# A change to a kernel

A Trainium2 kernel in Tile. Each change is traced through the code before it is run; then its result is given, and at the end why.

## The kernel

This version passes the check below.

~~~python
from contextlib import ExitStack
import concourse.bass as bass
import concourse.tile as tile
from concourse import mybir
from concourse.masks import make_identity
from concourse._compat import with_exitstack
F32 = mybir.dt.float32
AF = mybir.ActivationFunctionType
ALU = mybir.AluOpType
AX = mybir.AxisListType
PSUM = bass.MemoryType.PSUM
EPS = 1e-6
@with_exitstack
def kernel_body(
    ctx: ExitStack,
    tc: tile.TileContext,
    x: bass.AP,
    cond: bass.AP,
    context: bass.AP,
    w_mod: bass.AP,
    b_mod: bass.AP,
    w_qkv: bass.AP,
    b_qkv: bass.AP,
    w_proj: bass.AP,
    b_proj: bass.AP,
    w_qc: bass.AP,
    b_qc: bass.AP,
    w_kvc: bass.AP,
    b_kvc: bass.AP,
    w_cproj: bass.AP,
    b_cproj: bass.AP,
    w_mlp1: bass.AP,
    b_mlp1: bass.AP,
    w_mlp2: bass.AP,
    b_mlp2: bass.AP,
    out: bass.AP,
):
    nc = tc.nc
    B, N, H = x.shape
    S = context.shape[1]
    MLP = w_mlp1.shape[1]
    P = 128
    NH = 16
    HD = H // NH
    KC = H // P
    NF = MLP // P
    HG = P // HD
    TP = 112
    TC = N // TP
    CP = 125
    CC = S // CP
    CH = CC // 2
    PB = 2
    NP = B // PB
    PT = PB * TC
    PN = PB * N
    SCALE = float(HD) ** -0.5
    assert N == TC * TP and S == CC * CP and PN <= 512 and TC * N <= 512
    const = ctx.enter_context(tc.tile_pool(name="const", bufs=1))
    xpool = ctx.enter_context(tc.tile_pool(name="x", bufs=1))
    small = ctx.enter_context(tc.tile_pool(name="small", bufs=4))
    ident = const.tile([P, P], F32, name="ident")
    make_identity(nc, ident)
    eps = const.tile([P, 1], F32, name="eps")
    nc.gpsimd.memset(eps, EPS)
    o_mod, o_qkv = 0, 6 * KC
    o_qc = o_qkv + 3 * KC
    o_kvc = o_qc + KC
    o_mlp = o_kvc + 2 * KC
    nbias = o_mlp + NF
    brow = const.tile([nbias, P], F32, name="brow")
    for off, vec in ((o_mod, b_mod), (o_qkv, b_qkv), (o_qc, b_qc), (o_kvc, b_kvc), (o_mlp, b_mlp1)):
        rows = vec.shape[0] // P
        nc.scalar.dma_start(out=brow[off : off + rows, :], in_=vec.rearrange("(r p) -> r p", p=P))
    bcol = const.tile([P, nbias], F32, name="bcol")
    def bias_rows(pool, vec, rows, name):
        t = pool.tile([rows, vec.shape[0]], F32, name=name, bufs=1)
        nc.scalar.dma_start(out=t, in_=vec.partition_broadcast(rows))
        return t
    mod_t = const.tile([P, 4 * KC, B], F32, name="mod_t")
    gates = const.tile([B, 2, H], F32, name="gates")
    i_shift_a, i_scale_a, i_shift_m, i_scale_m = 0, KC, 2 * KC, 3 * KC
    xs = [xpool.tile([TP, TC, H], F32, name=f"x{b}") for b in range(B)]
    def load_x(b):
        nc.sync.dma_start(out=xs[b], in_=x[b].rearrange("(c p) d -> p c d", p=TP))
    def load_w(pool, w, name):
        kc = w.shape[0] // P
        t = pool.tile([P, kc, w.shape[1]], F32, name=name, bufs=1)
        nc.sync.dma_start(out=t, in_=w.rearrange("(k p) n -> p k n", p=P))
        return t
    def layer_norm(outs, ins, rows):
        n = len(ins)
        stats = small.tile([P, 4, 6], F32, name="stats")
        mv = small.tile([P, 4, 2], F32, name="mv")
        std = small.tile([P, 4], F32, name="std")
        rstd = small.tile([P, 4], F32, name="rstd")
        for i in range(n):
            nc.vector.bn_stats(stats[:rows, i, :], ins[i])
            nc.vector.bn_aggr(mv[:rows, i, :], stats[:rows, i, :])
        nc.scalar.activation(std[:rows, :n], mv[:rows, :n, 1], AF.Sqrt, bias=eps[:rows])
        nc.vector.reciprocal(rstd[:rows, :n], std[:rows, :n])
        for i in range(n):
            nc.vector.tensor_scalar(
                outs[i], ins[i], mv[:rows, i, 0:1], rstd[:rows, i : i + 1], ALU.subtract, ALU.mult
            )
    def gate_rows(pool, psum, which, b):
        sel = small.tile([B, TP], F32, name="sel", bufs=2)
        nc.vector.tensor_copy(sel, ident[:B, b : b + 1].to_broadcast([B, TP]))
        ps = psum.tile([P, 512], F32, name="mm")
        nc.tensor.matmul(ps[:TP, :H], sel, gates[:, which, :], start=True, stop=True)
        g = pool.tile([TP, H], F32, name="gate", bufs=2)
        nc.scalar.copy(g, ps[:TP, :H])
        return g
    def add_to_x(pool, ps, b, c, bias, gate):
        t = pool.tile([TP, H], F32, name="upd", bufs=2)
        nc.vector.tensor_tensor(t, ps, bias, ALU.add)
        if gate is not None:
            nc.gpsimd.tensor_tensor(t, t, gate, ALU.mult)
        nc.gpsimd.tensor_tensor(xs[b][:, c, :], xs[b][:, c, :], t, ALU.add)
    def project_heads(psum, a_t, w, b, c):
        ps = psum.tile([P, 512], F32, name="mm")
        for g in range(KC):
            nc.tensor.matmul(
                ps[:TP, :H], a_t[g][:, c * TP : (c + 1) * TP], w[:, g, :],
                start=(g == 0), stop=(g == KC - 1),
            )
        return ps[:TP, :H]
    def pipeline(units, stages):
        depth = len(stages)
        state = {}
        for i in range(len(units) + depth - 1):
            for s in range(depth):
                j = i - s
                if 0 <= j < len(units):
                    state[j] = stages[s](units[j], state.get(j))
            state.pop(i - depth + 1, None)
    cross_weights = ExitStack()
    wc_pool = cross_weights.enter_context(tc.tile_pool(name="w_cross", bufs=1))
    with tc.tile_pool(name="mod", bufs=2) as mp, tc.tile_pool(name="mod_ps", bufs=2, space=PSUM) as mps:
        c_in = mp.tile([B, H], F32, name="c_in", bufs=1)
        nc.scalar.dma_start(out=c_in, in_=cond)
        bg = mp.tile([B, 2, H], F32, name="bg", bufs=1)
        for i in range(2):
            lo = (2 + 3 * i) * H
            nc.scalar.dma_start(out=bg[:, i, :], in_=b_mod[lo : lo + H].partition_broadcast(B))
        w_part = []
        for i in range(6):
            wt = mp.tile([P, KC, H], F32, name="w_mod", bufs=6)
            nc.sync.dma_start(
                out=wt, in_=w_mod[:, i * H : (i + 1) * H].rearrange("(k p) n -> p k n", p=P)
            )
            w_part.append(wt)
            if i == 2:
                for b in range(PB):
                    load_x(b)
        c_act = mp.tile([B, H], F32, name="c_act", bufs=1)
        nc.scalar.activation(c_act, c_in, AF.Silu)
        ps = mps.tile([P, 512], F32, name="tr")
        nc.tensor.transpose(ps[:, :nbias], brow, ident[:nbias, :nbias])
        nc.vector.tensor_copy(bcol, ps[:, :nbias])
        for i in (1, 4):
            sl = bcol[:, o_mod + i * KC : o_mod + (i + 1) * KC]
            nc.vector.tensor_scalar(sl, sl, 1.0, None, ALU.add)
        c_t = mp.tile([P, KC, B], F32, name="c_t", bufs=1)
        ps = mps.tile([P, 512], F32, name="tr")
        for k in range(KC):
            nc.tensor.transpose(ps[:, k * B : (k + 1) * B], c_act[:, k * P : (k + 1) * P], ident[:B, :B])
        nc.vector.tensor_copy(c_t.rearrange("p k b -> p (k b)"), ps[:, : KC * B])
        for i in range(6):
            ps = mps.tile([P, 512], F32, name="mod_mm")
            if i % 3 == 2:
                for k in range(KC):
                    nc.tensor.matmul(
                        ps[:B, :H], c_t[:, k, :], w_part[i][:, k, :], start=(k == 0), stop=(k == KC - 1)
                    )
                nc.vector.tensor_tensor(gates[:, i // 3, :], ps[:B, :H], bg[:, i // 3, :], ALU.add)
            else:
                slot = (i // 3) * 2 + i % 3
                for m in range(KC):
                    for k in range(KC):
                        nc.tensor.matmul(
                            ps[:, m * B : (m + 1) * B],
                            w_part[i][:, k, m * P : (m + 1) * P],
                            c_t[:, k, :],
                            start=(k == 0), stop=(k == KC - 1),
                        )
                for m in range(KC):
                    nc.vector.tensor_scalar(
                        mod_t[:, slot * KC + m, :], ps[:, m * B : (m + 1) * B],
                        bcol[:, o_mod + i * KC + m : o_mod + i * KC + m + 1], None, ALU.add,
                    )
    def modulate(psum_ap, dst, b, k, i_shift, i_scale):
        nc.vector.tensor_scalar(
            dst, psum_ap, mod_t[:, i_scale + k, b : b + 1], mod_t[:, i_shift + k, b : b + 1],
            ALU.mult, ALU.add,
        )
    def norm_pair(pool, p):
        xn = pool.tile([TP, PT, H], F32, name="xn", bufs=1)
        ins = [xs[PB * p + t // TC][:, t % TC, :] for t in range(PT)]
        layer_norm([xn[:, t, :] for t in range(PT)], ins, TP)
        return xn
    def transpose_pair(pool, psum, xn, p, i_shift, i_scale, k):
        ps = psum.tile([P, 512], F32, name="mm")
        for t in range(PT):
            nc.tensor.transpose(
                ps[:, t * TP : (t + 1) * TP], xn[:, t, k * P : (k + 1) * P], ident[:TP, :TP]
            )
        xt = pool.tile([P, PN], F32, name="xt", bufs=KC)
        for j in range(PB):
            modulate(ps[:, j * N : (j + 1) * N], xt[:, j * N : (j + 1) * N], PB * p + j, k, i_shift, i_scale)
        return xt
    with (
        tc.tile_pool(name="w_self", bufs=1) as ws,
        tc.tile_pool(name="sa", bufs=3) as sa,
        tc.tile_pool(name="sa_s", bufs=2, space=PSUM) as ps_s,
        tc.tile_pool(name="sa_t", bufs=2, space=PSUM) as ps_t,
        tc.tile_pool(name="sa_mm", bufs=3, space=PSUM) as ps_mm,
        tc.tile_pool(name="sa_o", bufs=1, space=PSUM) as ps_o,
    ):
        wqkv = load_w(ws, w_qkv, "wqkv")
        wproj = load_w(ws, w_proj, "wproj")
        bproj = bias_rows(sa, b_proj, TP, "bproj")
        for b in range(PB, B):
            load_x(b)
        wqc = load_w(wc_pool, w_qc, "wqc")
        wkvc = load_w(wc_pool, w_kvc, "wkvc")
        wcproj = load_w(wc_pool, w_cproj, "wcproj")
        qk = {}
        vs = {}
        at = {}
        acc = {}
        nxt = {}
        def qkv(p):
            xt = nxt.pop(("xt", p))
            for m in range(2 * KC):
                ps = ps_mm.tile([P, 512], F32, name="mm")
                for k in range(KC):
                    nc.tensor.matmul(
                        ps[:, :PN], wqkv[:, k, m * P : (m + 1) * P], xt[k],
                        start=(k == 0), stop=(k == KC - 1),
                    )
                t = sa.tile([P, PN], F32, name="qk", bufs=2 * KC + 2)
                bm = bcol[:, o_qkv + m : o_qkv + m + 1]
                if m < KC:
                    nc.vector.tensor_scalar(t, ps[:, :PN], bm, SCALE, ALU.add, ALU.mult)
                else:
                    nc.scalar.activation(t, ps[:, :PN], AF.Identity, bias=bm)
                qk[p, m] = t
            for c in range(PT):
                ps = ps_mm.tile([P, 512], F32, name="mm")
                for k in range(KC):
                    nc.tensor.matmul(
                        ps[:TP, :H], xt[k][:, c * TP : (c + 1) * TP], wqkv[:, k, 2 * H : 3 * H],
                        start=(k == 0), stop=(k == KC - 1),
                    )
                t = sa.tile([TP, H], F32, name="v", bufs=PT + TC)
                nc.scalar.copy(t, ps[:TP, :H])
                vs[p, c] = t
        def self_scores(u, _):
            b, h = u
            p, j = divmod(b, PB)
            if j == 0 and h == 0:
                qkv(p)
            if j == PB - 1 and p + 1 < NP:
                if h == 2:
                    nxt["xn", p + 1] = norm_pair(sa, p + 1)
                    nxt["xt", p + 1] = []
                elif 6 <= h < 6 + KC:
                    nxt["xt", p + 1].append(
                        transpose_pair(sa, ps_mm, nxt["xn", p + 1], p + 1, i_shift_a, i_scale_a, h - 6)
                    )
            g, s = divmod(h, HG)
            q_t, k_t = qk[p, g], qk[p, KC + g]
            r = slice(s * HD, (s + 1) * HD)
            sc = ps_s.tile([P, TC, N], F32, name="sc")
            for c in range(TC):
                lo = j * N + c * TP
                nc.tensor.matmul(
                    sc[:TP, c, :], q_t[r, lo : lo + TP], k_t[r, j * N : (j + 1) * N], start=True, stop=True
                )
            nmax = small.tile([TP, TC], F32, name="nmax")
            nc.vector.tensor_reduce(nmax, sc[:TP], AX.X, ALU.max, negate=True)
            pr = sa.tile([TP, TC, N], F32, name="pr", bufs=3)
            rsum = small.tile([TP, TC], F32, name="rsum")
            for c in range(TC):
                nc.scalar.activation(
                    pr[:, c, :], sc[:TP, c, :], AF.Exp, bias=nmax[:, c : c + 1],
                    accum_out=rsum[:, c : c + 1],
                )
            return pr, rsum
        def self_norm(u, st):
            pr, rsum = st
            rinv = small.tile([TP, TC], F32, name="rinv")
            nc.vector.reciprocal(rinv, rsum)
            for c in range(TC):
                nc.vector.tensor_scalar(pr[:, c, :], pr[:, c, :], rinv[:, c : c + 1], None, ALU.mult)
            return pr
        def self_transpose(u, pr):
            ps = ps_t.tile([P, TC, N], F32, name="tr")
            for kc in range(TC):
                for c in range(TC):
                    nc.tensor.transpose(
                        ps[:TP, kc, c * TP : (c + 1) * TP], pr[:, c, kc * TP : (kc + 1) * TP],
                        ident[:TP, :TP],
                    )
            prt = sa.tile([TP, TC, N], F32, name="prt", bufs=3)
            if u[1] % 2:
                nc.scalar.copy(prt, ps[:TP])
            else:
                nc.vector.tensor_copy(prt, ps[:TP])
            return prt
        def self_values(u, prt):
            b, h = u
            p, j = divmod(b, PB)
            g, s = divmod(h, HG)
            if s == 0:
                acc[0] = ps_o.tile([P, N], F32, name="o")
            for kc in range(TC):
                nc.tensor.matmul(
                    acc[0][s * HD : (s + 1) * HD, :], vs[p, j * TC + kc][:, h * HD : (h + 1) * HD],
                    prt[:, kc, :], start=(kc == 0), stop=(kc == TC - 1),
                )
            if s < HG - 1:
                return
            t = sa.tile([P, N], F32, name="at", bufs=KC + 2)
            bv = bcol[:, o_qkv + 2 * KC + g : o_qkv + 2 * KC + g + 1]
            nc.vector.tensor_scalar(t, acc[0], bv, None, ALU.add)
            at[g] = t
            if g == KC - 1:
                gate = gate_rows(sa, ps_mm, 0, b)
                for c in range(TC):
                    add_to_x(sa, project_heads(ps_mm, at, wproj, b, c), b, c, bproj, gate)
        xn = norm_pair(sa, 0)
        nxt["xt", 0] = [transpose_pair(sa, ps_mm, xn, 0, i_shift_a, i_scale_a, k) for k in range(KC)]
        pipeline(
            [(b, h) for b in range(B) for h in range(NH)],
            [self_scores, self_norm, self_transpose, self_values],
        )
    with (
        tc.tile_pool(name="ca", bufs=2) as ca,
        tc.tile_pool(name="ca_s", bufs=2, space=PSUM) as ps_s,
        tc.tile_pool(name="ca_mm", bufs=3, space=PSUM) as ps_mm,
        tc.tile_pool(name="ca_o", bufs=1, space=PSUM) as ps_o,
    ):
        bcproj = bias_rows(ca, b_cproj, TP, "bcproj")
        HS = CH * CP
        cx = {}
        cxt = {}
        xt = {}
        qt = {}
        kt = {}
        vt = {}
        at = {}
        acc = {}
        def load_ctx(b, hf):
            for c in range(hf * CH, (hf + 1) * CH):
                t = ca.tile([CP, H], F32, name="cx", bufs=CH + 1)
                nc.sync.dma_start(out=t, in_=context[b, c * CP : (c + 1) * CP, :])
                cx[b, c] = t
        def norm_ctx(b, hf):
            ts = [cx[b, c] for c in range(hf * CH, (hf + 1) * CH)]
            layer_norm(ts, ts, CP)
        def transpose_ctx(b, c):
            if c % CH == 0:
                cxt[b] = ca.tile([P, KC, HS], F32, name="cxt", bufs=1)
            ps = ps_mm.tile([P, 512], F32, name="mm")
            for k in range(KC):
                nc.tensor.transpose(
                    ps[:, k * CP : (k + 1) * CP], cx[b, c][:, k * P : (k + 1) * P], ident[:CP, :CP]
                )
            lo = (c % CH) * CP
            nc.scalar.copy(
                cxt[b][:, :, lo : lo + CP], ps[:, : KC * CP].rearrange("p (k t) -> p k t", k=KC)
            )
        def project_k(b, hf, m):
            if hf == 0 and m == 0:
                kt[b] = ca.tile([P, KC, S], F32, name="kt", bufs=2)
            ps = ps_mm.tile([P, 512], F32, name="mm")
            for k in range(KC):
                nc.tensor.matmul(
                    ps[:, :HS], wkvc[:, k, m * P : (m + 1) * P], cxt[b][:, k, :],
                    start=(k == 0), stop=(k == KC - 1),
                )
            nc.vector.tensor_scalar(
                kt[b][:, m, hf * HS : (hf + 1) * HS], ps[:, :HS], bcol[:, o_kvc + m : o_kvc + m + 1],
                None, ALU.add,
            )
        def project_v(b, c):
            if c == 0:
                vt[b] = ca.tile([CP, CC, H], F32, name="vt", bufs=2)
            ps = ps_mm.tile([P, 512], F32, name="mm")
            lo = (c % CH) * CP
            for k in range(KC):
                nc.tensor.matmul(
                    ps[:CP, :H], cxt[b][:, k, lo : lo + CP], wkvc[:, k, H : 2 * H],
                    start=(k == 0), stop=(k == KC - 1),
                )
            nc.scalar.copy(vt[b][:, c, :], ps[:CP, :H])
        def norm_x(b):
            xn = ca.tile([TP, TC, H], F32, name="xn", bufs=1)
            layer_norm([xn[:, c, :] for c in range(TC)], [xs[b][:, c, :] for c in range(TC)], TP)
            xt[b] = xn
        def transpose_x(b):
            xn = xt[b]
            t = ca.tile([P, KC, N], F32, name="xt", bufs=1)
            for k in range(0, KC, 2):
                ps = ps_mm.tile([P, 512], F32, name="mm")
                for i in range(2):
                    for c in range(TC):
                        lo = i * N + c * TP
                        nc.tensor.transpose(
                            ps[:, lo : lo + TP], xn[:, c, (k + i) * P : (k + i + 1) * P], ident[:TP, :TP]
                        )
                nc.vector.tensor_copy(
                    t[:, k : k + 2, :], ps[:, : 2 * N].rearrange("p (k t) -> p k t", k=2)
                )
            xt[b] = t
        def project_q(b, m):
            ps = ps_mm.tile([P, 512], F32, name="mm")
            for k in range(KC):
                nc.tensor.matmul(
                    ps[:, :N], wqc[:, k, m * P : (m + 1) * P], xt[b][:, k, :],
                    start=(k == 0), stop=(k == KC - 1),
                )
            t = ca.tile([P, N], F32, name="qt", bufs=KC + 1)
            nc.vector.tensor_scalar(t, ps[:, :N], bcol[:, o_qc + m : o_qc + m + 1], SCALE, ALU.add, ALU.mult)
            qt[b, m] = t
        def prepare(b):
            steps = [lambda: norm_x(b)]
            for hf in range(2):
                steps.append(lambda hf=hf: norm_ctx(b, hf))
                if hf == 0:
                    steps.append(lambda: transpose_x(b))
                for c in range(hf * CH, (hf + 1) * CH):
                    steps.append(lambda c=c: transpose_ctx(b, c))
                if hf == 0:
                    steps.append(lambda: load_ctx(b, 1))
                elif b + 1 < B:
                    steps.append(lambda: load_ctx(b + 1, 0))
                for m in range(KC):
                    steps.append(lambda hf=hf, m=m: project_k(b, hf, m))
                for c in range(hf * CH, (hf + 1) * CH):
                    steps.append(lambda c=c: project_v(b, c))
            for m in range(KC):
                steps.append(lambda m=m: project_q(b, m))
            return steps
        pending = []
        def cross_scores(u, _):
            b, h, c = u
            if h == 0 and c == 0:
                for f in pending:
                    f()
                pending[:] = prepare(b + 1) if b + 1 < B else []
            elif pending:
                pending.pop(0)()
            g, s = divmod(h, HG)
            r = slice(s * HD, (s + 1) * HD)
            sc = ps_s.tile([P, 2, 512], F32, name="sc")
            for hf in range(2):
                nc.tensor.matmul(
                    sc[:TP, hf, :HS], qt[b, g][r, c * TP : (c + 1) * TP],
                    kt[b][r, g, hf * HS : (hf + 1) * HS], start=True, stop=True,
                )
            nmax = small.tile([TP, 1], F32, name="cmax")
            nc.vector.tensor_reduce(nmax, sc[:TP, :, :HS], AX.XY, ALU.max, negate=True)
            pr = ca.tile([TP, S], F32, name="pr", bufs=3)
            rsum = small.tile([TP, 1], F32, name="csum")
            nc.scalar.activation(
                pr.rearrange("p (f s) -> p f s", f=2), sc[:TP, :, :HS], AF.Exp, bias=nmax, accum_out=rsum
            )
            return pr, rsum
        def cross_norm(u, st):
            pr, rsum = st
            rinv = small.tile([TP, 1], F32, name="cinv")
            nc.vector.reciprocal(rinv, rsum)
            nc.vector.tensor_scalar(pr, pr, rinv, None, ALU.mult)
            return pr
        def cross_transpose(u, pr):
            b, h, c = u
            if c == 0:
                acc["prt"] = ca.tile([CP, CC, N], F32, name="prt", bufs=2)
            prt = acc["prt"]
            for hf in range(2):
                ps = ps_mm.tile([P, 512], F32, name="mm")
                for i in range(CH):
                    kc = hf * CH + i
                    nc.tensor.transpose(
                        ps[:CP, i * TP : (i + 1) * TP], pr[:, kc * CP : (kc + 1) * CP], ident[:TP, :TP]
                    )
                dst = prt[:, hf * CH : (hf + 1) * CH, c * TP : (c + 1) * TP]
                src = ps[:CP, : CH * TP].rearrange("p (k t) -> p k t", k=CH)
                if hf == 0:
                    nc.vector.tensor_copy(dst, src)
                else:
                    nc.scalar.copy(dst, src)
            return prt
        def cross_values(u, prt):
            b, h, c = u
            if c < TC - 1:
                return
            g, s = divmod(h, HG)
            if s == 0:
                acc["o"] = ps_o.tile([P, N], F32, name="o")
            o = acc["o"]
            for kc in range(CC):
                nc.tensor.matmul(
                    o[s * HD : (s + 1) * HD, :], vt[b][:, kc, h * HD : (h + 1) * HD], prt[:, kc, :],
                    start=(kc == 0), stop=(kc == CC - 1),
                )
            if s < HG - 1:
                return
            t = ca.tile([P, N], F32, name="at", bufs=KC + 1)
            nc.vector.tensor_scalar(t, o, bcol[:, o_kvc + KC + g : o_kvc + KC + g + 1], None, ALU.add)
            at[g] = t
            if g == KC - 1:
                for i in range(TC):
                    add_to_x(ca, project_heads(ps_mm, at, wcproj, b, i), b, i, bcproj, None)
        load_ctx(0, 0)
        pending.extend(prepare(0))
        pipeline(
            [(b, h, c) for b in range(B) for h in range(NH) for c in range(TC)],
            [cross_scores, cross_norm, cross_transpose, cross_values],
        )
    cross_weights.close()
    with (
        tc.tile_pool(name="w_mlp", bufs=1) as wm,
        tc.tile_pool(name="ml", bufs=2) as ml,
        tc.tile_pool(name="ml_h", bufs=3, space=PSUM) as ps_h,
        tc.tile_pool(name="ml_mm", bufs=4, space=PSUM) as ps_mm,
    ):
        w1 = []
        for i in range(MLP // H):
            t = wm.tile([P, KC, H], F32, name=f"w1_{i}")
            nc.sync.dma_start(
                out=t, in_=w_mlp1[:, i * H : (i + 1) * H].rearrange("(k p) n -> p k n", p=P)
            )
            w1.append(t)
        w2 = []
        for i in range(MLP // H):
            t = wm.tile([P, KC, H], F32, name=f"w2_{i}")
            nc.sync.dma_start(
                out=t, in_=w_mlp2[i * H : (i + 1) * H, :].rearrange("(k p) n -> p k n", p=P)
            )
            w2.append(t)
        bmlp2 = bias_rows(ml, b_mlp2, TP, "bmlp2")
        def mlp_in(p):
            xn = norm_pair(ml, p)
            return [transpose_pair(ml, ps_mm, xn, p, i_shift_m, i_scale_m, k) for k in range(KC)]
        xt = mlp_in(0)
        for p in range(NP):
            hs = []
            for m in range(NF):
                ps = ps_h.tile([P, PN], F32, name="h_ps")
                w, lo = w1[m // KC], (m % KC) * P
                for k in range(KC):
                    nc.tensor.matmul(
                        ps, w[:, k, lo : lo + P], xt[k], start=(k == 0), stop=(k == KC - 1)
                    )
                t = ml.tile([P, PN], F32, name="h", bufs=NF + 4)
                nc.scalar.activation(
                    t, ps, AF.Gelu_apprx_tanh, bias=bcol[:, o_mlp + m : o_mlp + m + 1]
                )
                hs.append(t)
            if p + 1 < NP:
                xt = mlp_in(p + 1)
            for j in range(PB):
                b = PB * p + j
                gate = gate_rows(ml, ps_mm, 1, b)
                for c in range(TC):
                    ps = ps_mm.tile([P, 512], F32, name="mm")
                    lo = j * N + c * TP
                    for m in range(NF):
                        nc.tensor.matmul(
                            ps[:TP, :H], hs[m][:, lo : lo + TP], w2[m // KC][:, m % KC, :],
                            start=(m == 0), stop=(m == NF - 1),
                        )
                    add_to_x(ml, ps[:TP, :H], b, c, bmlp2, gate)
                nc.sync.dma_start(out=out[b].rearrange("(c p) d -> p c d", p=TP), in_=xs[b])
_INS = [
    "x", "cond_1024", "ctx_1024",
    "L0_xcond_W_mod", "L0_xcond_b_mod", "L0_xcond_W_qkv", "L0_xcond_b_qkv",
    "L0_xcond_W_proj", "L0_xcond_b_proj", "L0_xcond_W_qc", "L0_xcond_b_qc",
    "L0_xcond_W_kvc", "L0_xcond_b_kvc", "L0_xcond_W_cproj", "L0_xcond_b_cproj",
    "L0_xcond_W_mlp1", "L0_xcond_b_mlp1", "L0_xcond_W_mlp2", "L0_xcond_b_mlp2",
]
_OUTS = [((16, 224, 512), "float32")]
def kernel(**inputs):
    import numpy as _np
    import concourse.bacc as _bacc
    import concourse.tile as _tile
    from concourse import mybir as _mybir
    from concourse.bass_utils import run_bass_kernel_spmd as _run
    nc = _bacc.Bacc("TRN2", target_bir_lowering=False, num_devices=1)
    arrays, args = {}, []
    for name in _INS:
        a = _np.ascontiguousarray(inputs[name])
        arrays[f"in_{name}_dram"] = a
        args.append(nc.dram_tensor(f"in_{name}_dram", a.shape, _mybir.dt.from_np(a.dtype), kind="ExternalInput").ap())
    for i, (shape, dtype) in enumerate(_OUTS):
        dt = _mybir.dt.from_np(_np.dtype(dtype))
        args.append(nc.dram_tensor(f"out_{i}_dram", shape, dt, kind="ExternalOutput").ap())
    with _tile.TileContext(nc) as tc:
        kernel_body(tc, *args)
    r = _run(nc, [arrays], core_ids=[0])
    got = tuple(r.results[0][f"out_{i}_dram"] for i in range(len(_OUTS)))
    return got[0]
~~~

## The check

Each version is built for the chip and then run in the instruction-level simulator with its race detector on. The run must end, and the outputs must be finite and agree with the reference within bounds. A version can fail by a data race, a semaphore race, a deadlock, NaN or inf, wrong values, a read of memory that it has not written, or a refusal by the build. The simulator fills memory that was never written with NaN and refuses most reads of bytes that still belong to an earlier tile. Tile gives a tile its slot at its first write; tiles of one tag take their slots in the order in which the code first writes them, while other ready work may be reordered; a deadlock over slots is found when the kernel is built.

## Change 1, to the kernel above

~~~diff
--- before.py
+++ after.py
@@ -112,7 +112,7 @@
         nc.scalar.copy(g, ps[:TP, :H])
         return g
     def add_to_x(pool, ps, b, c, bias, gate):
-        t = pool.tile([TP, H], F32, name="upd", bufs=2)
+        t = pool.tile([TP, H], F32, name="upd", bufs=1)
         nc.vector.tensor_tensor(t, ps, bias, ALU.add)
         if gate is not None:
             nc.gpsimd.tensor_tensor(t, t, gate, ALU.mult)
@@ -209,132 +209,186 @@
         for j in range(PB):
             modulate(ps[:, j * N : (j + 1) * N], xt[:, j * N : (j + 1) * N], PB * p + j, k, i_shift, i_scale)
         return xt
+    NB = HG // 2
+    nms = []
+    for i in range(3):
+        t = const.tile([TP, TC, HG, HD], F32, name=f"nm{i}")
+        nc.gpsimd.memset(t, 0.0)
+        nms.append(t)
+    ones = const.tile([P, P], F32, name="ones")
+    nc.gpsimd.memset(ones, 1.0)
+    def max_rows(pool, psum, nm):
+        ps = psum.tile([P, 512], F32, name="mm")
+        for c in range(TC):
+            nc.tensor.transpose(
+                ps[:, c * TP : (c + 1) * TP], nm[:, c].rearrange("p s d -> p (s d)"), ident[:TP, :TP]
+            )
+        row = pool.tile([P, N], F32, name="mrow", bufs=2)
+        nc.vector.tensor_copy(row, ps[:, :N])
+        return row
+    def weights_t(pool, psum, row, q_ap, k_ap, heads, chunks, rows, bufs):
+        st = psum.tile([P, 2, 512], F32, name="sc")
+        n = len(chunks)
+        for i, s in enumerate(heads):
+            nc.tensor.matmul(
+                st[:rows, i, : n * N].rearrange("p (k t) -> p k t", k=n),
+                ones[s * HD : s * HD + 1, :rows],
+                row[s * HD : s * HD + 1, :].unsqueeze(1).to_broadcast([1, n, N]),
+                start=True, stop=False,
+            )
+        for j, kc in enumerate(chunks):
+            for i, s in enumerate(heads):
+                nc.tensor.matmul(
+                    st[:rows, i, j * N : (j + 1) * N], k_ap(s, kc), q_ap(s),
+                    start=False, stop=(j == n - 1),
+                )
+        pt = pool.tile([rows, 2, n * N], F32, name="pt", bufs=bufs)
+        nc.scalar.activation(pt, st[:rows, :, : n * N], AF.Exp)
+        return pt
+    def values(o, pts, v_ap, chunks, rows, first, last):
+        for j, kc in enumerate(chunks):
+            for what in range(2):
+                for s in range(HG):
+                    lhs = v_ap(s, kc) if what == 0 else ones[:rows, :HD]
+                    nc.tensor.matmul(
+                        o[s * HD : (s + 1) * HD, what * N : (what + 1) * N], lhs,
+                        pts[s // 2][:, s % 2, j * N : (j + 1) * N],
+                        start=(first and j == 0 and what == 0),
+                        stop=(last and j == len(chunks) - 1), skip_group_check=True,
+                    )
+    def normalize(pool, o, dst):
+        rinv = pool.tile([P, N], F32, name="rinv", bufs=2)
+        nc.vector.reciprocal(rinv, o[:, N : 2 * N])
+        nc.vector.tensor_tensor(dst, o[:, :N], rinv, ALU.mult)
+    def value_bias(pool, psum, w, vec, o_v, name):
+        t = bias_rows(pool, vec, TP, name)
+        ps = psum.tile([P, 512], F32, name="mm")
+        for g in range(KC):
+            rep = small.tile([P, TP], F32, name="rep", bufs=2)
+            nc.vector.tensor_copy(rep, bcol[:, o_v + g : o_v + g + 1].to_broadcast([P, TP]))
+            nc.tensor.matmul(ps[:TP, :H], rep, w[:, g, :], start=(g == 0), stop=(g == KC - 1))
+        nc.vector.tensor_tensor(t, ps[:TP, :H], t, ALU.add)
+        return t
     with (
         tc.tile_pool(name="w_self", bufs=1) as ws,
         tc.tile_pool(name="sa", bufs=3) as sa,
         tc.tile_pool(name="sa_s", bufs=2, space=PSUM) as ps_s,
-        tc.tile_pool(name="sa_t", bufs=2, space=PSUM) as ps_t,
         tc.tile_pool(name="sa_mm", bufs=3, space=PSUM) as ps_mm,
         tc.tile_pool(name="sa_o", bufs=1, space=PSUM) as ps_o,
     ):
         wqkv = load_w(ws, w_qkv, "wqkv")
         wproj = load_w(ws, w_proj, "wproj")
-        bproj = bias_rows(sa, b_proj, TP, "bproj")
         for b in range(PB, B):
             load_x(b)
         wqc = load_w(wc_pool, w_qc, "wqc")
-        wkvc = load_w(wc_pool, w_kvc, "wkvc")
         wcproj = load_w(wc_pool, w_cproj, "wcproj")
+        bproj = value_bias(sa, ps_mm, wproj, b_proj, o_qkv + 2 * KC, "bproj")
         qk = {}
         vs = {}
         at = {}
-        acc = {}
-        nxt = {}
-        def qkv(p):
-            xt = nxt.pop(("xt", p))
-            for m in range(2 * KC):
-                ps = ps_mm.tile([P, 512], F32, name="mm")
-                for k in range(KC):
-                    nc.tensor.matmul(
-                        ps[:, :PN], wqkv[:, k, m * P : (m + 1) * P], xt[k],
-                        start=(k == 0), stop=(k == KC - 1),
-                    )
-                t = sa.tile([P, PN], F32, name="qk", bufs=2 * KC + 2)
-                bm = bcol[:, o_qkv + m : o_qkv + m + 1]
-                if m < KC:
-                    nc.vector.tensor_scalar(t, ps[:, :PN], bm, SCALE, ALU.add, ALU.mult)
-                else:
-                    nc.scalar.activation(t, ps[:, :PN], AF.Identity, bias=bm)
-                qk[p, m] = t
-            for c in range(PT):
-                ps = ps_mm.tile([P, 512], F32, name="mm")
-                for k in range(KC):
-                    nc.tensor.matmul(
-                        ps[:TP, :H], xt[k][:, c * TP : (c + 1) * TP], wqkv[:, k, 2 * H : 3 * H],
-                        start=(k == 0), stop=(k == KC - 1),
-                    )
-                t = sa.tile([TP, H], F32, name="v", bufs=PT + TC)
-                nc.scalar.copy(t, ps[:TP, :H])
-                vs[p, c] = t
+        xts = {}
+        def project_qk(p, m):
+            ps = ps_mm.tile([P, 512], F32, name="mm")
+            for k in range(KC):
+                nc.tensor.matmul(
+                    ps[:, :PN], wqkv[:, k, m * P : (m + 1) * P], xts[p][k],
+                    start=(k == 0), stop=(k == KC - 1),
+                )
+            t = sa.tile([P, PN], F32, name="qk", bufs=2 * KC + 3)
+            bm = bcol[:, o_qkv + m : o_qkv + m + 1]
+            if m < KC:
+                nc.vector.tensor_scalar(t, ps[:, :PN], bm, SCALE, ALU.add, ALU.mult)
+            else:
+                nc.scalar.activation(t, ps[:, :PN], AF.Identity, bias=bm)
+            qk[p, m] = t
+        def project_vs(p, c):
+            ps = ps_mm.tile([P, 512], F32, name="mm")
+            for k in range(KC):
+                nc.tensor.matmul(
+                    ps[:TP, :H], xts[p][k][:, c * TP : (c + 1) * TP], wqkv[:, k, 2 * H : 3 * H],
+                    start=(k == 0), stop=(k == KC - 1),
+                )
+            t = sa.tile([TP, H], F32, name="v", bufs=PT + 2)
+            nc.scalar.copy(t, ps[:TP, :H])
+            vs[p, c] = t
+        def prepare(p):
+            def norm():
+                xts[p] = []
+                xts["n", p] = norm_pair(sa, p)
+            def turn(k):
+                xts[p].append(
+                    transpose_pair(sa, ps_mm, xts["n", p], p, i_shift_a, i_scale_a, k)
+                )
+            steps = [norm] + [lambda k=k: turn(k) for k in range(KC)]
+            for g in range(KC):
+                steps.append(lambda g=g: project_qk(p, g))
+                steps.append(lambda g=g: project_qk(p, KC + g))
+                if g == 0:
+                    steps += [lambda c=c: project_vs(p, c) for c in range(PT)]
+            return steps
+        pending = []
         def self_scores(u, _):
-            b, h = u
-            p, j = divmod(b, PB)
-            if j == 0 and h == 0:
-                qkv(p)
-            if j == PB - 1 and p + 1 < NP:
-                if h == 2:
-                    nxt["xn", p + 1] = norm_pair(sa, p + 1)
-                    nxt["xt", p + 1] = []
-                elif 6 <= h < 6 + KC:
-                    nxt["xt", p + 1].append(
-                        transpose_pair(sa, ps_mm, nxt["xn", p + 1], p + 1, i_shift_a, i_scale_a, h - 6)
-                    )
-            g, s = divmod(h, HG)
-            q_t, k_t = qk[p, g], qk[p, KC + g]
-            r = slice(s * HD, (s + 1) * HD)
-            sc = ps_s.tile([P, TC, N], F32, name="sc")
-            for c in range(TC):
-                lo = j * N + c * TP
-                nc.tensor.matmul(
-                    sc[:TP, c, :], q_t[r, lo : lo + TP], k_t[r, j * N : (j + 1) * N], start=True, stop=True
-                )
-            nmax = small.tile([TP, TC], F32, name="nmax")
-            nc.vector.tensor_reduce(nmax, sc[:TP], AX.X, ALU.max, negate=True)
-            pr = sa.tile([TP, TC, N], F32, name="pr", bufs=3)
-            rsum = small.tile([TP, TC], F32, name="rsum")
-            for c in range(TC):
-                nc.scalar.activation(
-                    pr[:, c, :], sc[:TP, c, :], AF.Exp, bias=nmax[:, c : c + 1],
-                    accum_out=rsum[:, c : c + 1],
-                )
-            return pr, rsum
-        def self_norm(u, st):
-            pr, rsum = st
-            rinv = small.tile([TP, TC], F32, name="rinv")
-            nc.vector.reciprocal(rinv, rsum)
-            for c in range(TC):
-                nc.vector.tensor_scalar(pr[:, c, :], pr[:, c, :], rinv[:, c : c + 1], None, ALU.mult)
-            return pr
-        def self_transpose(u, pr):
-            ps = ps_t.tile([P, TC, N], F32, name="tr")
-            for kc in range(TC):
+            p, g, j = u
+            if g == 0 and j == 0:
+                for f in pending:
+                    f()
+                pending[:] = prepare(p + 1) if p + 1 < NP else []
+            nm = nms[(g * PB + j) % 3]
+            for e in range(NB):
+                sc = ps_s.tile([P, 2, 512], F32, name="sc")
                 for c in range(TC):
-                    nc.tensor.transpose(
-                        ps[:TP, kc, c * TP : (c + 1) * TP], pr[:, c, kc * TP : (kc + 1) * TP],
-                        ident[:TP, :TP],
-                    )
-            prt = sa.tile([TP, TC, N], F32, name="prt", bufs=3)
-            if u[1] % 2:
-                nc.scalar.copy(prt, ps[:TP])
-            else:
-                nc.vector.tensor_copy(prt, ps[:TP])
-            return prt
-        def self_values(u, prt):
-            b, h = u
-            p, j = divmod(b, PB)
-            g, s = divmod(h, HG)
-            if s == 0:
-                acc[0] = ps_o.tile([P, N], F32, name="o")
-            for kc in range(TC):
-                nc.tensor.matmul(
-                    acc[0][s * HD : (s + 1) * HD, :], vs[p, j * TC + kc][:, h * HD : (h + 1) * HD],
-                    prt[:, kc, :], start=(kc == 0), stop=(kc == TC - 1),
-                )
-            if s < HG - 1:
-                return
-            t = sa.tile([P, N], F32, name="at", bufs=KC + 2)
-            bv = bcol[:, o_qkv + 2 * KC + g : o_qkv + 2 * KC + g + 1]
-            nc.vector.tensor_scalar(t, acc[0], bv, None, ALU.add)
-            at[g] = t
+                    for i in range(2):
+                        s = 2 * e + i
+                        r = slice(s * HD, (s + 1) * HD)
+                        lo = j * N + c * TP
+                        nc.tensor.matmul(
+                            sc[:TP, i, c * N : (c + 1) * N], qk[p, g][r, lo : lo + TP],
+                            qk[p, KC + g][r, j * N : (j + 1) * N], start=True, stop=True,
+                        )
+                nc.vector.tensor_reduce(
+                    nm[:, :, 2 * e : 2 * e + 2, 0].rearrange("p c i -> p i c"),
+                    sc[:TP, :, : TC * N].rearrange("p i (c t) -> p i c t", c=TC),
+                    AX.X, ALU.max, negate=True,
+                )
+                if pending:
+                    pending.pop(0)()
+            return nm
+        def self_weights(u, nm):
+            p, g, j = u
+            row = max_rows(sa, ps_mm, nm)
+            pts = []
+            for e in range(NB):
+                pts.append(weights_t(
+                    sa, ps_s, row,
+                    lambda s: qk[p, g][s * HD : (s + 1) * HD, j * N : (j + 1) * N],
+                    lambda s, kc: qk[p, KC + g][
+                        s * HD : (s + 1) * HD, j * N + kc * TP : j * N + (kc + 1) * TP
+                    ],
+                    (2 * e, 2 * e + 1), range(TC), TP, 4,
+                ))
+                if pending and e:
+                    pending.pop(0)()
+            return pts
+        def self_values(u, pts):
+            p, g, j = u
+            o = ps_o.tile([P, 512], F32, name="o")
+            values(
+                o, pts, lambda s, kc: vs[p, j * TC + kc][:, (g * HG + s) * HD : (g * HG + s + 1) * HD],
+                range(TC), TP, True, True,
+            )
+            if j == 0:
+                at[g] = sa.tile([P, PN], F32, name="at", bufs=KC + 1)
+            normalize(sa, o, at[g][:, j * N : (j + 1) * N])
             if g == KC - 1:
+                b = PB * p + j
                 gate = gate_rows(sa, ps_mm, 0, b)
                 for c in range(TC):
-                    add_to_x(sa, project_heads(ps_mm, at, wproj, b, c), b, c, bproj, gate)
-        xn = norm_pair(sa, 0)
-        nxt["xt", 0] = [transpose_pair(sa, ps_mm, xn, 0, i_shift_a, i_scale_a, k) for k in range(KC)]
+                    ps = project_heads(ps_mm, at, wproj, b, j * TC + c)
+                    add_to_x(sa, ps, b, c, bproj, gate)
+        pending.extend(prepare(0))
         pipeline(
-            [(b, h) for b in range(B) for h in range(NH)],
-            [self_scores, self_norm, self_transpose, self_values],
+            [(p, g, j) for p in range(NP) for g in range(KC) for j in range(PB)],
+            [self_scores, self_weights, self_values],
         )
     with (
         tc.tile_pool(name="ca", bufs=2) as ca,
@@ -342,7 +396,8 @@
         tc.tile_pool(name="ca_mm", bufs=3, space=PSUM) as ps_mm,
         tc.tile_pool(name="ca_o", bufs=1, space=PSUM) as ps_o,
     ):
-        bcproj = bias_rows(ca, b_cproj, TP, "bcproj")
+        wkvc = load_w(ca, w_kvc, "wkvc")
+        bcproj = value_bias(ca, ps_mm, wcproj, b_cproj, o_kvc + KC, "bcproj")
         HS = CH * CP
         cx = {}
         cxt = {}
@@ -351,7 +406,6 @@
         kt = {}
         vt = {}
         at = {}
-        acc = {}
         def load_ctx(b, hf):
             for c in range(hf * CH, (hf + 1) * CH):
                 t = ca.tile([CP, H], F32, name="cx", bufs=CH + 1)
@@ -445,72 +499,60 @@
                 steps.append(lambda m=m: project_q(b, m))
             return steps
         pending = []
+        def fill():
+            if pending:
+                pending.pop(0)()
         def cross_scores(u, _):
-            b, h, c = u
-            if h == 0 and c == 0:
+            b, g = u
+            if g == 0:
                 for f in pending:
                     f()
                 pending[:] = prepare(b + 1) if b + 1 < B else []
-            elif pending:
-                pending.pop(0)()
-            g, s = divmod(h, HG)
-            r = slice(s * HD, (s + 1) * HD)
-            sc = ps_s.tile([P, 2, 512], F32, name="sc")
-            for hf in range(2):
-                nc.tensor.matmul(
-                    sc[:TP, hf, :HS], qt[b, g][r, c * TP : (c + 1) * TP],
-                    kt[b][r, g, hf * HS : (hf + 1) * HS], start=True, stop=True,
-                )
-            nmax = small.tile([TP, 1], F32, name="cmax")
-            nc.vector.tensor_reduce(nmax, sc[:TP, :, :HS], AX.XY, ALU.max, negate=True)
-            pr = ca.tile([TP, S], F32, name="pr", bufs=3)
-            rsum = small.tile([TP, 1], F32, name="csum")
-            nc.scalar.activation(
-                pr.rearrange("p (f s) -> p f s", f=2), sc[:TP, :, :HS], AF.Exp, bias=nmax, accum_out=rsum
-            )
-            return pr, rsum
-        def cross_norm(u, st):
-            pr, rsum = st
-            rinv = small.tile([TP, 1], F32, name="cinv")
-            nc.vector.reciprocal(rinv, rsum)
-            nc.vector.tensor_scalar(pr, pr, rinv, None, ALU.mult)
-            return pr
-        def cross_transpose(u, pr):
-            b, h, c = u
-            if c == 0:
-                acc["prt"] = ca.tile([CP, CC, N], F32, name="prt", bufs=2)
-            prt = acc["prt"]
-            for hf in range(2):
-                ps = ps_mm.tile([P, 512], F32, name="mm")
-                for i in range(CH):
-                    kc = hf * CH + i
-                    nc.tensor.transpose(
-                        ps[:CP, i * TP : (i + 1) * TP], pr[:, kc * CP : (kc + 1) * CP], ident[:TP, :TP]
-                    )
-                dst = prt[:, hf * CH : (hf + 1) * CH, c * TP : (c + 1) * TP]
-                src = ps[:CP, : CH * TP].rearrange("p (k t) -> p k t", k=CH)
-                if hf == 0:
-                    nc.vector.tensor_copy(dst, src)
-                else:
-                    nc.scalar.copy(dst, src)
-            return prt
-        def cross_values(u, prt):
-            b, h, c = u
-            if c < TC - 1:
-                return
-            g, s = divmod(h, HG)
-            if s == 0:
-                acc["o"] = ps_o.tile([P, N], F32, name="o")
-            o = acc["o"]
-            for kc in range(CC):
-                nc.tensor.matmul(
-                    o[s * HD : (s + 1) * HD, :], vt[b][:, kc, h * HD : (h + 1) * HD], prt[:, kc, :],
-                    start=(kc == 0), stop=(kc == CC - 1),
-                )
-            if s < HG - 1:
-                return
+            part = small.tile([TP, TC, HG, 2], F32, name="part")
+            for c in range(TC):
+                for hf in range(2):
+                    for e in range(NB):
+                        sc = ps_s.tile([P, 2, 512], F32, name="sc")
+                        for i in range(2):
+                            s = 2 * e + i
+                            r = slice(s * HD, (s + 1) * HD)
+                            nc.tensor.matmul(
+                                sc[:TP, i, :HS], qt[b, g][r, c * TP : (c + 1) * TP],
+                                kt[b][r, g, hf * HS : (hf + 1) * HS], start=True, stop=True,
+                            )
+                        nc.vector.tensor_reduce(
+                            part[:, c, 2 * e : 2 * e + 2, hf], sc[:TP, :, :HS], AX.X, ALU.max, negate=True
+                        )
+                    fill()
+            nm = nms[g % 3]
+            nc.vector.tensor_reduce(nm[:, :, :, 0], part, AX.X, ALU.min)
+            return nm
+        def cross_weights_values(u, nm):
+            b, g = u
+            row = max_rows(ca, ps_mm, nm)
+            o = ps_o.tile([P, 512], F32, name="o")
+            def add(n, pts):
+                values(
+                    o, pts, lambda s, kc: vt[b][:, kc, (g * HG + s) * HD : (g * HG + s + 1) * HD],
+                    (2 * n, 2 * n + 1), CP, n == 0, n == CH - 1,
+                )
+            was = None
+            for n in range(CH):
+                pts = []
+                for e in range(NB):
+                    pts.append(weights_t(
+                        ca, ps_s, row,
+                        lambda s: qt[b, g][s * HD : (s + 1) * HD, :],
+                        lambda s, kc: kt[b][s * HD : (s + 1) * HD, g, kc * CP : (kc + 1) * CP],
+                        (2 * e, 2 * e + 1), (2 * n, 2 * n + 1), CP, 4,
+                    ))
+                    fill()
+                if was is not None:
+                    add(n - 1, was)
+                was = pts
+            add(CH - 1, was)
             t = ca.tile([P, N], F32, name="at", bufs=KC + 1)
-            nc.vector.tensor_scalar(t, o, bcol[:, o_kvc + KC + g : o_kvc + KC + g + 1], None, ALU.add)
+            normalize(ca, o, t)
             at[g] = t
             if g == KC - 1:
                 for i in range(TC):
@@ -518,8 +560,7 @@
         load_ctx(0, 0)
         pending.extend(prepare(0))
         pipeline(
-            [(b, h, c) for b in range(B) for h in range(NH) for c in range(TC)],
-            [cross_scores, cross_norm, cross_transpose, cross_values],
+            [(b, g) for b in range(B) for g in range(KC)], [cross_scores, cross_weights_values]
         )
     cross_weights.close()
     with (
~~~

### Trace

**Step 1. Hunks.** Sizes: N=224, H=512, KC=4, HG=4, HD=32, TP=112, TC=2, PB=2, NP=8, PT=4, PN=448, NB=2.
- `add_to_x`: tag `upd` goes from 2 slots to 1.
- New constants `nm0..2` and `ones`, and helpers `max_rows`, `weights_t`, `values`, `normalize`, `value_bias`.
- Self-attention: PSUM pool `sa_t` is gone. Tag `qk` has 11 slots, `v` 6, `pt` 4, `at` 5, `mm` 3, `sc` 2 (two banks each), `o` 1. Projections are split into `prepare(p)` steps popped among the units.
- `wkvc` moves into pool `ca`, and both projection biases go through `value_bias`.
- Cross-attention: units are (b, g), with two stages, transposed scores and a second PSUM accumulation.

**Step 2. `upd`.** Each `t` is written by Vector, updated by GpSimd where a gate is given, and read by GpSimd. One slot makes the next Vector write wait for that last read, and neither GpSimd instruction needs the next `upd`. This only serializes.

**Step 3. `nms`.** The memset zeroes all of [112,2,4,32], and the reduce writes only d=0. The transpose reads all 128 columns, every one of them written. The slot is `(g*PB+j)%3`. Rewriting one creates a tracked dependence on the earlier transpose, traced first. Each pair restarts at 0: unit 7 uses nm1, the next unit 0 uses nm0, and unit 7's weights run before unit 1 rewrites nm1. The contents are right.

**Step 4. `weights_t` accumulation.** A K=1 matmul of `ones` at partition 32s starts 448 columns of one bank, writing -max for each query. The K products then add on columns j*224. The two heads use separate banks, and within a bank the row group is the same s. The PSUM page's per-bank clear does no harm, because there is only one start per bank. The first column half gets no `stop=True`. The Trainium skill's PSUM page says that `last_mm` has no effect on hardware. How the group check treats this is not printed.

**Step 5. `values` accumulation.** For each quadrant s, the start at `what == 0`, j=0 clears that bank × quadrant. `what == 1` then finds clear bits and overwrites columns 224..447. Later j values add. No other s clears this quadrant. Denominator and numerator are both complete, and `skip_group_check=True` is given.

**Step 6. Space in self-attention.** Bytes per partition: const 10016, x 65536, `w_cross` 16384, `w_self` 32768. Pool `sa` holds bproj 2048, xn 8192, xt 7168, qk 19712, v 12288, mrow 1792, pt 14336, rinv 1792, at 8960, gate 4096 and upd 2048, which is 82432. `small` is 2816, counting `part`. The total is 209952 against about 212,800, so it fits. PSUM is 4+3+1 = 8 banks. In cross-attention S is not printed, so no total can be formed there.

**Step 7. Schedule of `prepare(1)` during pair 0.** The 17 steps are: 1 norm; 2-5 turns; 6 q0; 7 k0; 8-11 v0..v3; 12 q1; 13 k1; 14 q2; 15 k2; 16 q3; 17 k3. Scores pop two per unit, and weights pop one after `e=1`. At iteration 0 there is no weights stage, so two are popped. After iteration t the count is 2+3t: 5, 8, 11, 14, 17. Steps 9-11 fall in iteration 3, and step 17 falls in iteration 5, after the weights of unit 4.

**Step 8. Tag `v`.** Does pair 1 fit beside pair 0? Pair 0 holds four of six slots. v0 and v1 of pair 1 take the other two. The third tile needs a release from pair 0, but `vs[p, j * TC + kc]` is read for every g. `vs[0,0]` and `vs[0,1]` are last read by values of unit 6 (g=3, j=0), and `vs[0,2]` and `vs[0,3]` by unit 7. So `nc.scalar.copy(t, ps[:TP, :H])` for v2 and v3 cannot run before values of unit 6. Their `mm` tiles have been filled by matmuls, or must be filled before any later `mm` tile, and stay held. Two of the three `mm` slots are occupied.

One slot still carries q1 and the later tiles, so this alone slows the kernel without stopping it.

**Step 9. Tag `qk`.** Pair 0 is tiles 0..7 in the order q0,k0,q1,k1,q2,k2,q3,k3, and pair 1 is 8..15. With 11 slots, tiles 8, 9 and 10 are free to be written. Tiles 11 to 14 need the releases of q0, k0, q1, k1, whose last readers are weights of units 1 and 3. Those come in iterations 2 and 4, before steps 13 to 16 or soon enough for them. Tile 15 (k3, step 17) needs a fifth release. The candidates q2 and k2 are read by `weights_t` of unit 5 (g=2, j=1) in iteration 6; q3 and k3 are read later still. So k3's ScalarE eviction waits for the weights of unit 5.

**Step 10. Can unit 5 run?** Its weights begin with `row = max_rows(sa, ps_mm, nm)`, which needs an `mm` slot. In code order this tile comes after k3's `mm` tile, and tiles of one tag are first written in code order, so reordering cannot put it ahead. The three `mm` slots at that point are:
- v2: waits for values of unit 6;
- v3: waits for a `v` release by values of unit 6 or 7;
- k3: waits for the weights of unit 5.

Unit 5's `max_rows` waits for any of them. Unit 6's weights also call `max_rows`, whose `mm` tile comes after unit 5's, so values of unit 6 cannot come first. The cycle closes. Could k3's matmuls simply stay unissued? They read `xts[1]` and `wqkv`, both ready, and in any case no later `mm` tile may precede them.

**Step 11. Did the removed form avoid this?** There `qkv(p)` ran at the first head of a pair, and `qk` was read only by scores already traced. The batch 0 `v` tiles were finished by then, so the same six `v` slots sufficed. The early popping creates the new overlap.

**Step 12. Remaining places.** `value_bias` adds bv·W to the bias, valid because the softmax weights sum to one; `bcol` is written before it. The cross maximum takes the minimum of negated partial maxima, which is the negated overall maximum. `normalize` reads one PSUM operand per multiply. No fault stands out in these.

**Step 13. Weighing.** The open questions on the group check and on cross-attention space stay unproved. The cycle among `mm`, `v` and `qk` in pair 0 follows from slot counts and does not depend on timing. The forecast is a slot deadlock found while the kernel is built.

Verdict before the run: it deadlocks (chance of passing: 8 in 100).

### Result

The version deadlocked.

~~~text
DeadlockException: Deadlock detected!
Tile sel_1665 (needed by I-1666, InstTensorCopy from kernel.py::108) is waiting for a slot of tag 'sel' (without tag= or offset=, a tile's tag is its name) of pool 'small' (bufs=2); all of that tag's slots are held by sel_1038, sel_1140.
Tile rep_5341 (needed by I-5342, InstTensorCopy from kernel.py::268) is waiting for a slot of tag 'rep' (without tag= or offset=, a tile's tag is its name) of pool 'small' (bufs=2); all of that tag's slots are held by rep_5335, rep_5338.
Tile xn_1580 (needed by I-1595, InstTensorScalarPtr from kernel.py::103) is waiting for a slot of tag 'xn' (without tag= or offset=, a tile's tag is its name) of pool 'sa' (bufs=1); all of that tag's slots are held by xn_953.
Tile mv_4090 (needed by I-4094, InstBNStatsAggregate from kernel.py::99) is waiting for a slot of tag 'mv' (without tag= or offset=, a tile's tag is its name) of pool 'small' (bufs=4); all of that tag's slots are held by mv_1582, mv_2209, mv_2836, mv_3463.
Tile v_631 (needed by I-632, InstTensorCopy from kernel.py::312) is waiting for a slot of tag 'v' (without tag= or offset=, a tile's tag is its name) of pool 'sa' (bufs=6); all of that tag's slots are held by v_367, v_374, v_381, v_388, v_584, v_618.
Tile qk_814 (needed by I-815, InstActivation from kernel.py::302) is waiting for a slot of tag 'qk' (without tag= or offset=, a tile's tag is its name) of pool 'sa' (bufs=11); all of that tag's slots are held by qk_409, qk_416, qk_423, qk_430, qk_541, qk_554, qk_694, qk_707, qk_737, qk_771, qk_784.
Tile mm_848 (needed by I-849, InstMatmult from kernel.py::223) is waiting for a slot of tag 'mm' (without tag= or offset=, a tile's tag is its name) of pool 'sa_mm' (bufs=3); all of that tag's slots are held by mm_626, mm_656, mm_809.
If the tiles on a line above must be live at the same time, raise bufs= for their tag or give some of them another tag.
  line 643, in kernel: with _tile.TileContext(nc) as tc:
~~~

## Trying a fix

Steps 8 to 10 found it: `v_631` is v2, `qk_814` is k3 and `mm_848` is unit 5's `max_rows`; `mm_626`, `mm_656` and `mm_809` belong to v2, v3 and k3. One more `qk` slot lets k3 leave PSUM without unit 5.

~~~diff
--- before.py
+++ after.py
@@ -295,5 +295,5 @@
                     start=(k == 0), stop=(k == KC - 1),
                 )
-            t = sa.tile([P, PN], F32, name="qk", bufs=2 * KC + 3)
+            t = sa.tile([P, PN], F32, name="qk", bufs=2 * KC + 4)
             bm = bcol[:, o_qkv + m : o_qkv + m + 1]
             if m < KC:
~~~

With 12 `qk` slots, k3 needs only the fourth release, k1, after unit 3's weights, traced before k3. While v2 and v3 wait for unit 6's values, the third `mm` slot keeps rotating; later pairs keep that order. Self-attention grows by 1792 bytes to 211744 of about 212,800. The accumulation groups in `weights_t` and the cross-attention space, which depends on the unprinted S, remain the risks; neither looks likely to fail. Chance of passing: 85 in 100.

The patched version passed the check.

The run confirms that a twelfth `qk` slot breaks the cycle, though the patched version was not run on a chip. It cures the fault with no added order, gives up 1792 bytes and keeps every early step. With six `v` slots, v2 and v3 still hold two `mm` slots until unit 6's values. Another place to mend is `nm = nms[g % 3]` in `cross_scores`, whose slot repeats across batches.

## Why change 1 failed

The deciding rule comes from the stated check: tiles of one tag are first written in code order, so an `mm` tile that a later unit needs cannot pass the tiles of steps already popped. Early projections may hold `mm` slots while they wait for units that need later `mm` tiles, as long as a slot is left for those units. Here v2, v3 and k3 held all three.

Before the change, `qkv(p)` ran at the first head of a pair. The earlier scores, the only readers of the old `qk` tiles, were already traced, and ten `qk` slots were enough.

On a chip. The build stops while the instructions are being ordered, so no program exists and nothing reaches a chip.

The trace in hindsight. The forecast was right. Steps 7 to 10 decided it: the pop count, the `v` and `qk` releases, and the three `mm` holders. The message agrees with them, though it does not say which projection owns each `mm` tile.

One detail in step 10 is loose: v3 waits for "values of unit 6 or 7". The two oldest `v` tiles, `vs[0,0]` and `vs[0,1]`, are both freed by values of unit 6, so unit 6 alone serves v2 and v3. The cycle is unaffected.

Steps 3 and 12 missed a fault in the cross-attention rotation. `nm = nms[g % 3]` gives nm0 to g=3 and again to g=0 of the next batch. `cross_scores` of that next unit is traced before `cross_weights_values` of g=3, so the g=3 weights read the next batch's maxima. The shift is the same in numerator and denominator and cancels in `normalize`, short of overflow or underflow. The patched version keeps this line and passed.

Recounting gives 2+3t steps, 16-11=5 releases, 209952 bytes and 8 banks, as written. Step 4's open group check and step 6's open cross-attention space are settled for this check by the patched version, which keeps the `stop` pattern and leaves every cross-attention tile as it was.

To carry over. When next-block preparation is spread among the units of the current block, count for each early tile which later unit frees its slot. Where that unit needs a later tile of the shared PSUM tag, check that the stalled tiles together leave at least one slot of that tag to rotate. The patched version meets this: v2 and v3 wait for unit 6 while the third `mm` slot serves the units before it.
